# A change to a kernel

A Trainium2 kernel in raw Bass. Each change is traced through the code before it is run; then its result is given, and at the end why.

## The reference

~~~python
import numpy as np
import jax
import jax.numpy as jnp
def _softmax(x, axis=-1):
    return jax.nn.softmax(x, axis=axis)
def _gelu(x):
    return jax.nn.gelu(x, approximate=True)
def _silu(x):
    return jax.nn.silu(x)
def _sigmoid(x):
    return jax.nn.sigmoid(x)
def _layernorm(x, axis=-1, eps=1e-05):
    m = jnp.mean(x, axis=axis, keepdims=True)
    v = jnp.var(x, axis=axis, keepdims=True)
    return (x - m) / jnp.sqrt(v + eps)
def _scatter_add(tgt, idx, src, axis=0):
    return tgt.at[idx].add(src)
def _segment_sum(src, seg, n):
    return jax.ops.segment_sum(src, seg, n)
kernel_name = 'mk_macaron_d1_jaxref_r8_92c561'
def setup_inputs(seed: int=0):
    np.random.seed(seed)
    _w = jnp.asarray
    def _L0_attn_setup():
        import jax, jax.numpy as jnp
        import numpy as np
        B, L, D_INNER, N_STATE, DT_RANK = (2, 128, 256, 16, 64)
        key = jax.random.key(seed)
        k0, k1, k2, k3 = jax.random.split(key, 4)
        x = jax.random.normal(k0, (B, L, D_INNER), dtype=jnp.float32)
        W_x = jax.random.normal(k1, (DT_RANK + 2 * N_STATE, D_INNER), dtype=jnp.float32) * 0.02
        W_dt = jax.random.uniform(k2, (D_INNER, DT_RANK), minval=-0.1, maxval=0.1, dtype=jnp.float32)
        inv_dt_min = float(np.log(np.expm1(0.001)))
        inv_dt_max = float(np.log(np.expm1(0.1)))
        b_dt = jax.random.uniform(k3, (D_INNER,), minval=inv_dt_min, maxval=inv_dt_max, dtype=jnp.float32)
        A_log = jnp.log(jnp.broadcast_to(jnp.arange(1, N_STATE + 1, dtype=jnp.float32), (D_INNER, N_STATE)))
        D = jnp.ones((D_INNER,), dtype=jnp.float32)
        return {'x': x, 'W_x': W_x, 'W_dt': W_dt, 'b_dt': b_dt, 'A_log': A_log, 'D': D}
    _L0_attn_in = _L0_attn_setup()
    def _L0_ffn_setup():
        import jax, jax.numpy as jnp
        import numpy as np
        SEQ, BS, D, F, E = (128, 2, 256, 256, 8)
        key = jax.random.key(seed)
        ks = jax.random.split(key, 8)
        s = 0.02
        return {'hidden_states': jax.random.normal(ks[0], (SEQ, BS, D), jnp.float32), 'router_w': jax.random.normal(ks[1], (D, E), jnp.float32) * s, 'gate_w': jax.random.normal(ks[2], (E, D, F), jnp.float32) * s, 'up_w': jax.random.normal(ks[3], (E, D, F), jnp.float32) * s, 'down_w': jax.random.normal(ks[4], (E, F, D), jnp.float32) * s, 'shared_gate_w': jax.random.normal(ks[5], (D, F), jnp.float32) * s, 'shared_up_w': jax.random.normal(ks[6], (D, F), jnp.float32) * s, 'shared_down_w': jax.random.normal(ks[7], (F, D), jnp.float32) * s}
    _L0_ffn_in = _L0_ffn_setup()
    _d = {'L0_attn_x': _L0_attn_in['x'], 'L0_attn_W_x': _L0_attn_in['W_x'], 'L0_attn_W_dt': _L0_attn_in['W_dt'], 'L0_attn_b_dt': _L0_attn_in['b_dt'], 'L0_attn_A_log': _L0_attn_in['A_log'], 'L0_attn_D': _L0_attn_in['D'], 'L0_ffn_router_w': _L0_ffn_in['router_w'], 'L0_ffn_gate_w': _L0_ffn_in['gate_w'], 'L0_ffn_up_w': _L0_ffn_in['up_w'], 'L0_ffn_down_w': _L0_ffn_in['down_w'], 'L0_ffn_shared_gate_w': _L0_ffn_in['shared_gate_w'], 'L0_ffn_shared_up_w': _L0_ffn_in['shared_up_w'], 'L0_ffn_shared_down_w': _L0_ffn_in['shared_down_w']}
    _x0 = _d['L0_attn_x']
    _d['L0_attn_x'] = jax.random.normal(jax.random.fold_in(jax.random.key(seed), 1), (4, 512, 256), dtype=_x0.dtype)
    del _x0
    return _d
def reference(L0_attn_x, L0_attn_W_x, L0_attn_W_dt, L0_attn_b_dt, L0_attn_A_log, L0_attn_D, L0_ffn_router_w, L0_ffn_gate_w, L0_ffn_up_w, L0_ffn_down_w, L0_ffn_shared_gate_w, L0_ffn_shared_up_w, L0_ffn_shared_down_w):
    def _L0_attn_ref(x, W_x, W_dt, b_dt, A_log, D):
        import jax, jax.numpy as jnp
        import numpy as np
        B, L, D_INNER, N_STATE, DT_RANK = (2, 128, 256, 16, 64)
        R = W_dt.shape[1]
        N = A_log.shape[1]
        x_proj = x @ W_x.T
        dt_x, Bm, Cm = jnp.split(x_proj, [R, R + N], axis=-1)
        dt = jax.nn.softplus(dt_x @ W_dt.T + b_dt)
        A = -jnp.exp(A_log)
        dA = jnp.exp(jnp.einsum('bld,dn->bldn', dt, A))
        dBx = jnp.einsum('bld,bln,bld->bldn', dt, Bm, x)
        def step(h, inp):
            dA_t, dBx_t, C_t = inp
            h = dA_t * h + dBx_t
            y_t = jnp.einsum('bdn,bn->bd', h, C_t)
            return (h, y_t)
        h0 = jnp.zeros((x.shape[0], x.shape[2], N), dtype=jnp.float32)
        _, ys = jax.lax.scan(step, h0, (dA.swapaxes(0, 1), dBx.swapaxes(0, 1), Cm.swapaxes(0, 1)))
        y = ys.swapaxes(0, 1) + x * D
        return y
    def _L0_ffn_ref(hidden_states, router_w, gate_w, up_w, down_w, shared_gate_w, shared_up_w, shared_down_w):
        import jax, jax.numpy as jnp
        import numpy as np
        SEQ, BS, D, F, E = (128, 2, 256, 256, 8)
        S, B, Dm = hidden_states.shape
        x = hidden_states.reshape(-1, Dm)
        logits = x @ router_w
        expert_idx = jnp.argmax(logits, axis=-1)
        score = jax.nn.sigmoid(jnp.max(logits, axis=-1))
        xs = x * score[:, None]
        n_experts = router_w.shape[1]
        out = jnp.zeros_like(x)
        for e in range(n_experts):
            m = (expert_idx == e)[:, None]
            xe = jnp.where(m, xs, 0.0)
            h = jax.nn.silu(xe @ gate_w[e]) * (xe @ up_w[e])
            out = out + jnp.where(m, h @ down_w[e], 0.0)
        shared = jax.nn.silu(x @ shared_gate_w) * (x @ shared_up_w) @ shared_down_w
        return (out + shared).reshape(S, B, Dm)
    x = L0_attn_x
    x = x + 0.5 * _L0_ffn_ref(_layernorm(x, axis=-1), L0_ffn_router_w, L0_ffn_gate_w, L0_ffn_up_w, L0_ffn_down_w, L0_ffn_shared_gate_w, L0_ffn_shared_up_w, L0_ffn_shared_down_w)
    x = x + _L0_attn_ref(_layernorm(x, axis=-1), L0_attn_W_x, L0_attn_W_dt, L0_attn_b_dt, L0_attn_A_log, L0_attn_D)
    x = x + 0.5 * _L0_ffn_ref(_layernorm(x, axis=-1), L0_ffn_router_w, L0_ffn_gate_w, L0_ffn_up_w, L0_ffn_down_w, L0_ffn_shared_gate_w, L0_ffn_shared_up_w, L0_ffn_shared_down_w)
    return x
_drawn_inputs = setup_inputs
def setup_inputs(seed=0):
    import zlib
    import numpy as np
    out = dict(_drawn_inputs(seed))
    spreads = {'L0_attn_D': (1.0, 0.2)}
    factors = {'L0_attn_W_x': 4.722,
     'L0_attn_W_dt': 8.0,
     'L0_attn_b_dt': 7.197,
     'L0_attn_A_log': 6.79,
     'L0_ffn_router_w': 8.0,
     'L0_ffn_gate_w': 8.0,
     'L0_ffn_up_w': 8.0,
     'L0_ffn_down_w': 8.0,
     'L0_ffn_shared_gate_w': 4.54,
     'L0_ffn_shared_up_w': 4.483,
     'L0_ffn_shared_down_w': 4.482}
    for name, (base, spread) in spreads.items():
        noise = np.random.default_rng([zlib.crc32(name.encode()), seed]).standard_normal(out[name].shape)
        drawn = base * np.exp(spread * noise) if base else spread * noise
        out[name] = jnp.asarray(drawn.astype(out[name].dtype))
    for name, factor in factors.items():
        out[name] = (out[name] * factor).astype(out[name].dtype)
    return out
~~~

## The kernel

This version passes the check below. Parts that the changes do not touch are left out, as marked.

~~~python
from contextlib import ExitStack
import concourse.bass as bass
from concourse import mybir
ALU = mybir.AluOpType
ACT = mybir.ActivationFunctionType
AX = mybir.AxisListType
F32 = mybir.dt.float32
BF16 = mybir.dt.bfloat16
I32 = mybir.dt.int32
U32 = mybir.dt.uint32
P = 128
LN_EPS = 1e-5
def macaron_kernel(nc, x, w_xT, w_dtT, b_dt, a_log, d_skip, router_w, gate_w, up_w, down_w,
                   sh_gate_w, sh_up_w, sh_down_w, out):
    BATCH, L, D = x.shape
    E, _, F = gate_w.shape
    R = w_dtT.shape[0]
    N = a_log.shape[1]
    KC = D // P
    LT = L // P
    GT = BATCH * LT
    TOK = GT * P
    RUNS = 2
    NR = GT + E - 1
    WIDE = (D + 2, 2 * D + 2)
    XR = 7
    AHEAD = 3
    RING = 4
    TURNS = 3
    STATES = BATCH * N
    BY_DVE = (((2, 2, 2, 1, 1, 2, 2, 2, 0, 0, 0, 1, 0, 1, 0, 1),) + ((1, 1, 2, 1, 1, 2, 2, 2, 0, 0, 0, 1, 0, 1, 0, 1),) * 2
              + ((1, 1, 2, 1, 1, 1, 1, 0, 1, 1, 1, 0, 1, 1, 1, 1),))
    ROUTES = (4, 8, 13)
    DRAINS = (10, 16, 19)
    SHARED = E
    assert D == F == KC * P and L == 512 and GT == 16 and E == 8 and NR == 23 and N == 16
    x_rows = x.rearrange("b l d -> (b l) d").rearrange("(t p) d -> p t d", p=P)
    rows = [nc.dram_tensor(f"rows{r}", [TOK, WIDE[r]], F32, kind="Internal").ap() for r in range(RUNS)]
    row_tiles = [t.rearrange("(t p) w -> p t w", p=P) for t in rows]
    rest = nc.dram_tensor("rest", [TOK, D], F32, kind="Internal").ap()
    rest_tiles = rest.rearrange("(t p) d -> p t d", p=P)
    token_out = nc.dram_tensor("token_out", [TOK, D], F32, kind="Internal").ap()
    c_dram = nc.dram_tensor("c_dram", [BATCH, N, L], F32, kind="Internal").ap()
    out_flat = out.rearrange("b l d -> (b l) d")
    token_out_tiles = token_out.rearrange("(t p) d -> p t d", p=P)
    with ExitStack() as ctx:
        def sb(name, shape, dt=F32):
            return ctx.enter_context(nc.sbuf_tensor(name, shape, dt))
        def sem(name):
            return ctx.enter_context(nc.semaphore(name))
        x_sb = sb("x_sb", [P, GT, D])
        xn_no = sb("xn_no", [P, GT, D + 2])
        xnT = sb("xnT", [P, KC, TOK])
        w_gu = sb("w_gu", [P, KC, E + 1, 2 * F])
        w_dn = sb("w_dn", [P, KC, E + 1, D])
        w_rt = sb("w_rt", [P, KC, E])
# ... lines 57 to 66 left out
        before = sb("before", [P, P], BF16)
# ... lines 68 to 82 left out
        cand = sb("cand", [P, GT, E])
        first = sb("first", [P, GT])
        onehot = sb("onehot", [P, E, GT], BF16)
        score = sb("score", [P, 3, GT])
        upto = sb("upto", [P, E, GT])
        over = sb("over", [P, E, GT])
        n_tiles = sb("n_tiles", [P, E])
        tiles_upto = sb("tiles_upto", [P, E])
        ones_e = sb("ones_e", [P, E])
        start_e = sb("start_e", [P, 2, E])
        slot_m = sb("slot_m", [P, 4, E, GT])
        slot_f = sb("slot_f", [P, GT])
        place = sb("place", [P, 3, GT])
        row_f = sb("row_f", [P, 2, NR])
        row_token = sb("row_token", [P, NR], U32)
        past = slot_m[:, 0:2].rearrange("p c e i -> p (c e i)")[:, 0:NR * E].rearrange("p (j e) -> p j e", e=E)
        expert_f = sb("expert_f", [P, NR])
        expert = sb("expert", [P, NR], I32)
        w_exp = sb("w_exp", [P, KC, L])
        tt = sb("tt", [P, 2, 4, P])
        th = sb("th", [P, 2, F])
        q_sb = sb("q_sb", [P, 2, F])
        h_sb = sb("h_sb", [P, 2, F])
        y_sb = sb("y_sb", [P, 4, D])
        da = sb("da", [P, RING, KC, L])
        hs = sb("hs", [P, RING, KC, L])
        dbx_t = sb("dbx_t", [P, TURNS, LT, D])
        gs = sb("gs", [P, 2, KC, L])
        c_sb = sb("c_sb", [P, RING, L])
        xn = xn_no[:, :, 0:D]
        sh_th = hs[:, 0]
        sh_q = hs[:, 1]
        sh_h = gs
        xr = da[:].rearrange("p u k t -> p (u k t)")[:, 0:XR * WIDE[1]].rearrange("p (u w) -> p u w", u=XR)
        of_place = dbx_t[:, 0].rearrange("p i d -> p (i d)").bitcast(BF16).rearrange("p (i q) -> p i q", i=GT)
        here = dbx_t[:, 2].rearrange("p i d -> p (i d)")[:, 0:GT * NR].rearrange("p (i j) -> p i j", i=GT)
# ... lines 119 to 125 left out
        pair = [ctx.enter_context(nc.psum_tensor(f"bank{2 * i}", [P, 2, 512], F32)) for i in range(4)]
        bank = [pair[i // 2][:, i % 2, :] for i in range(8)]
        H = bank[0:2]
        T, Y = bank[2], bank[3]
        YA = bank[6:8]
        YS = bank[4:6]
        DBX = (pair[0], pair[2])
        YR = (Y, YS[0])
        SEQ = [b[:, 0:2 * NR].rearrange("p (c j) -> p c j", c=2) for b in (YA[0], T)]
        B_T = Y[:, 0:BATCH * LT * N].rearrange("p (b i n) -> p b i n", b=BATCH, i=LT)
        LG = [b.rearrange("p (i e) -> p i e", e=E) for b in (YS[0][:, 0:GT * E], Y[:, 256:256 + GT * E])]
        RANKS = (YS[1][:, 0:E * GT], Y[:, 0:E * GT])
        COUNTS = (YS[1][:, E * GT:2 * E * GT], Y[:, E * GT:2 * E * GT])
        x_in = [sem(f"x_in{b}") for b in range(BATCH)]
        small_in = sem("small_in")
        a_log_in = sem("a_log_in")
        router_in = sem("router_in")
        shared_in = sem("shared_in")
        experts_in = sem("experts_in")
        consts = sem("consts")
        pool_chain = sem("pool_chain")
        dve_chain = sem("dve_chain")
        ln_stats, ln_rstd, ln_xn, ln_tp, ln_xnT = (sem(f"ln_{s}") for s in ("stats", "rstd", "xn", "tp", "xnT"))
        rt_logits, rt_top, rt_exp, rt_onehot, rt_count, rt_read, rt_expert, rt_score, rt_place, rt_seq, rt_ids = (
            sem(f"rt_{s}") for s in ("logits", "top", "exp", "onehot", "count", "read", "expert", "score", "place", "seq",
                                     "ids"))
        sh_gu, sh_tanh, sh_mul, sh_hidden, sh_y, sh_x = (
            sem(f"sh_{s}") for s in ("gu", "tanh", "mul", "hidden", "y", "x"))
        ff_gu, ff_tanh, ff_mul, ff_hidden, ff_tp, ff_tpc, ff_y, ff_yc = (
            sem(f"ff_{s}") for s in ("gu", "tanh", "mul", "hidden", "tp", "tpc", "y", "yc"))
        ff_in = [sem(f"ff_in{u}") for u in range(XR)]
        rest_in = [sem(f"rest_in{u}") for u in range(XR)]
        ff_out = [sem(f"ff_out{u}") for u in range(4)]
        xn_out = sem("xn_out")
        rest_out = sem("rest_out")
        rows_full = sem("rows_full")
        xr_set = sem("xr_set")
        da_zero = sem("da_zero")
        back_in = [sem(f"back_in{b}") for b in range(BATCH)]
        back_x = sem("back_x")
        a_ready = sem("a_ready")
        pj_all, pj_copy, pj_bt, pj_btc, pj_z, pj_abs, pj_max, pj_exp, pj_w, pj_rest, pj_ln, pj_sum, pj_dt, pj_tp, pj_dtx = (
            sem(f"pj_{s}") for s in ("all", "copy", "bt", "btc", "z", "abs", "max", "exp", "w", "rest", "ln", "sum", "dt", "tp",
                                     "dtx"))
        c_rows = sem("c_rows")
        c_in = [sem(f"c_in{u}") for u in range(RING)]
        sc_da, sc_act, sc_dve, sc_dbx, sc_h, sc_g, sc_tp, sc_x = (
            sem(f"sc_{s}") for s in ("da", "act", "dve", "dbx", "h", "g", "tp", "x"))
        sc_last = sem("sc_last")
        def pj_bank(b, k):
            return YA[k] if b == 0 else T
        def turn_bank(c, q):
            return ((T, Y), (T, H[0] if q < 2 else T), (T, T))[c][q % 2]
        def shared_banks(r, b, fo):
            return (H[0], H[1]) if fo == 0 else (YS[0], YS[1]) if r == 1 or b == 3 else (T, Y)
        def hidden_rows(r, b):
            return sg_h if (r, b) == (0, 3) else sh_h[:, b % 2]
        def shared_out(r, q):
            return YA[q % 2] if r == 1 or q // 2 == 3 else YS[q % 2]
        def states_by(engine, s):
            return sum(engine in (("dve",) if v else ()) + (("act",) if v < LT else ()) for v in sum(BY_DVE, ())[0:s])
        def last_one(s):
            return s == STATES - 1
        def seq(b):
            return slice((b % 2) * L, (b % 2 + 1) * L)
        block = ctx.enter_context(nc.Block())
        def uses(u):
            return len(range(u, NR, 4))
        def xr_uses(u):
            return len(range(u, NR, XR))
        @block.sync
        def _(sp):
            def rows_of(b):
                return slice(b * LT, (b + 1) * LT)
            for b in range(BATCH):
                sp.dma_start(x_sb[:, rows_of(b), :], x_rows[:, rows_of(b), :]).then_inc(x_in[b], 16)
                if b == 0:
                    sp.dma_start(w_rt[:], router_w.rearrange("(k p) e -> p k e", p=P)).then_inc(router_in, 16)
            sp.dma_start(w_gu[:, :, SHARED, 0:F], sh_gate_w.rearrange("(k p) f -> p k f", p=P)).then_inc(shared_in, 16)
            sp.dma_start(w_gu[:, :, SHARED, F:], sh_up_w.rearrange("(k p) f -> p k f", p=P)).then_inc(shared_in, 16)
            sp.dma_start(w_dn[:, :, SHARED, :], sh_down_w.rearrange("(k p) f -> p k f", p=P)).then_inc(shared_in, 16)
            for k in range(KC):
                for w, lo in ((gate_w, 0), (up_w, F)):
                    sp.dma_start(w_gu[:, k, 0:E, lo:lo + F],
                                 w[:, k * P:(k + 1) * P, :].rearrange("e p f -> p e f")).then_inc(experts_in, 16)
                sp.dma_start(w_dn[:, k, 0:E, :],
                             down_w[:, k * P:(k + 1) * P, :].rearrange("e p f -> p e f")).then_inc(experts_in, 16)
            sp.dma_start(w_x[:], w_xT.rearrange("(k p) r -> p k r", p=P)).then_inc(small_in, 16)
            sp.dma_start(w_dt[:], w_dtT).then_inc(small_in, 16)
            sp.dma_start(b_sb[:], b_dt).then_inc(small_in, 16)
            sp.dma_start(d_sb[:], d_skip).then_inc(small_in, 16)
            sp.dma_start(a_in[:], a_log.rearrange("(k p) n -> p k n", p=P)).then_inc(a_log_in, 16)
            def xn_rows(r):
                sp.wait_ge(rt_score, r + 1)
                for b in range(BATCH):
                    sp.dma_start(row_tiles[0][:, rows_of(b), :], xn_no[:, rows_of(b), :]).then_inc(xn_out, 16)
                for b in range(BATCH if r == 1 else 0):
                    sp.dma_start(row_tiles[1][:, rows_of(b), 0:D + 2], xn_no[:, rows_of(b), :]).then_inc(rows_full, 16)
            def rest_rows(b):
                sp.wait_ge(sh_x, GT // 2 + LT // 2 * (b + 1))
                sp.dma_start(rest_tiles[:, rows_of(b), :], x_sb[:, rows_of(b), :]).then_inc(rest_out, 16)
                sp.dma_start(row_tiles[1][:, rows_of(b), D + 2:], x_sb[:, rows_of(b), :]).then_inc(rows_full, 16)
            def rows_out(b):
                sp.wait_ge(pj_copy, b + 1)
                sp.dma_start(c_dram[b], proj[R + N:]).then_inc(c_rows, 16)
            def c_load(s):
                if s % N == 0:
                    sp.wait_ge(c_rows, 16 * (s // N + 1))
                if s >= RING:
                    sp.wait_ge(sc_g, s - RING + 1)
                sp.dma_start(c_sb[:, s % RING, :], c_dram[s // N, s % N:s % N + 1, :].to_broadcast([P, L])).then_inc(c_in[s % RING], 16)
            xn_rows(0)
            for u in range(4):
                sp.wait_ge(ff_out[u], 16 * uses(u))
            for b in range(BATCH):
                sp.dma_start(xn[:, rows_of(b), :], token_out_tiles[:, rows_of(b), :]).then_inc(back_in[b], 16)
            rows_out(0)
            for s in range(STATES):
                c_load(s)
                if s % N == 2 and s + N < STATES:
                    rows_out(s // N + 1)
            xn_rows(1)
            for b in range(BATCH):
                rest_rows(b)
            for u in range(4):
                sp.wait_ge(ff_out[u], 16 * uses(u) * RUNS)
        @block.gpsimd
        def _(pool):
            chain = [0]
            def link(ins):
                chain[0] += 1
                ins.then_inc(pool_chain, 1)
                pool.wait_ge(pool_chain, chain[0])
            nc.gpsimd.memset(ident[:], 0.0)
            nc.gpsimd.memset(neg_half[:], -0.5)
# ... lines 261 to 268 left out
            nc.gpsimd.iota(col_no[:], [[1, P]], base=0, channel_multiplier=0, allow_small_or_imprecise_dtypes=True)
            link(nc.gpsimd.iota(part_no[:], [[0, 1]], base=0, channel_multiplier=1, allow_small_or_imprecise_dtypes=True))
            nc.gpsimd.affine_select(out=ident[:], in_=ident[:], compare_op=ALU.not_equal, fill=1.0, base=0,
                                    pattern=[[-1, P]], channel_multiplier=1)
            nc.gpsimd.affine_select(out=before[:], in_=before[:], compare_op=ALU.is_gt, fill=0.0, base=0,
                                    pattern=[[1, P]], channel_multiplier=-1)
            nc.gpsimd.memset(keep[:, :, 0:1], 0.0).then_inc(consts, 1)
            def rstd_of(c, b):
                tiles = slice(b * LT, (b + 1) * LT)
                pool.wait_ge(ln_stats, BATCH * c + b + 1)
                link(nc.gpsimd.tensor_scalar(var_eps[:, tiles], mv[:, tiles, 1], 1.0, LN_EPS, ALU.mult, ALU.add))
                nc.gpsimd.tensor_tensor(rstd[:, tiles], var_eps[:, tiles], neg_half[:], ALU.pow).then_inc(ln_rstd, 1)
            def normalise(c, b):
                pool.wait_ge(ln_rstd, BATCH * c + b + 1)
                for i in range(LT * b, LT * (b + 1)):
                    nc.gpsimd.tensor_scalar(xn[:, i], x_sb[:, i, :], mv[:, i, 0:1], rstd[:, i:i + 1],
                                            ALU.subtract, ALU.mult).then_inc(ln_xn, 1)
            def experts(r):
                rows_back = (token_out, out_flat)[r]
                def gather(j, lo, hi, source, done):
                    u = j % XR
                    nc.gpsimd.indirect_dma_start(
                        out=xr[:, u, lo:hi], out_offset=None, in_=source,
                        in_offset=bass.IndirectOffsetOnAxis(ap=row_token[:, j:j + 1], axis=0),
                        bounds_check=TOK - 1, oob_is_err=False).then_inc(done[u], 16)
                pool.wait_ge(rt_ids, r + 1)
                pool.wait_ge(xn_out, 16 * BATCH * (r + 1))
                if r == 0:
                    pool.wait_ge(xr_set, 1)
                else:
                    pool.wait_ge(sc_h, STATES)
                for j in range(XR):
                    gather(j, 0, WIDE[0], rows[0], ff_in)
                if r == 1:
                    pool.wait_ge(rest_out, 16 * BATCH)
                    for j in range(XR):
                        gather(j, WIDE[0], WIDE[1], rest, rest_in)
                    pool.wait_ge(rows_full, 16 * 2 * BATCH)
                for j in range(NR):
                    pool.wait_ge(ff_yc, NR * r + j + 1)
                    nc.gpsimd.indirect_dma_start(
                        out=rows_back, out_offset=bass.IndirectOffsetOnAxis(ap=row_token[:, j:j + 1], axis=0),
                        in_=y_sb[:, j % 4, :], in_offset=None, bounds_check=TOK - 1, oob_is_err=False).then_inc(ff_out[j % 4], 16)
                    if j + XR < NR:
                        gather(j + XR, 0, WIDE[r], rows[r], ff_in)
                    if r == 1 and j in DRAINS:
                        nc.gpsimd.drain()
                if r == 0:
                    nc.gpsimd.drain()
            def combine(b):
                pool.wait_ge(sh_x, LT // 2 * (b + 1))
                pool.wait_ge(back_in[b], 16)
                tiles = slice(LT * b, LT * (b + 1))
                nc.gpsimd.tensor_tensor(x_sb[:, tiles], xn[:, tiles], x_sb[:, tiles], ALU.add).then_inc(back_x, 1)
            def scan(b):
                for n in range(N):
                    s = N * b + n
                    if last_one(s):
                        continue
                    pool.wait_ge(sc_h, s + 1)
                    pool.wait_ge(c_in[s % RING], 16 * (s // RING + 1))
                    if s >= 2:
                        pool.wait_ge(sc_tp, s - 1)
                    nc.gpsimd.tensor_tensor(gs[:, s % 2], hs[:, s % RING], c_sb[:, s % RING].unsqueeze(1).to_broadcast([P, KC, L]),
                                            ALU.mult).then_inc(sc_g, 1)
                    if b == 0 and n == 4:
                        combine(BATCH - 1)
# ... lines 336 to 342 left out
            for b in range(BATCH):
                rstd_of(0, b)
            nc.gpsimd.memset(xr, 0.0).then_inc(xr_set, 1)
            experts(0)
            nc.gpsimd.memset(da[:, :, :, 0:1], 0.0).then_inc(da_zero, 1)
            pool.wait_ge(small_in, 16 * 4)
            pool.wait_ge(consts, 1)
            for k in range(KC):
                nc.gpsimd.tensor_scalar(d_diag[:, k, :], ident[:], d_sb[:, k:k + 1], None, ALU.mult).then_inc(consts, 1)
            for b in range(BATCH - 1):
                rstd_of(1, b)
# ... lines 354 to 359 left out
        def _(act):
            def ln_copy(c, q):
                act.wait_ge(ln_tp, (GT // 2) * c + q + 1)
                src = turn_bank(c, q).rearrange("p (i k t) -> p i k t", i=2, k=KC)
                dst = xnT[:, :, 2 * q * P:(2 * q + 2) * P].rearrange("p k (i t) -> p i k t", i=2)
                nc.scalar.activation(dst, src, ACT.Copy).then_inc(ln_xnT, 1)
            def ln_copies(c, b):
                for q in range(2 * b, 2 * b + 2):
                    ln_copy(c, q)
            def shared_tanh(r, b, fo):
                u = 2 * BATCH * r + 2 * b + fo
                act.wait_ge(sh_gu, u + 1)
                if u >= 2:
                    act.wait_ge(sh_mul, u - 1)
                nc.scalar.activation(sh_th[:, u % 2], shared_banks(r, b, fo)[0], ACT.Tanh, scale=0.5).then_inc(sh_tanh, 1)
            def routed(r):
                def tanh(j):
                    act.wait_ge(ff_gu, NR * r + j + 1)
                    if r > 0 or j >= 2:
                        act.wait_ge(ff_mul, NR * r + j - 1)
                    nc.scalar.activation(th[:, j % 2], H[j % 2][:, 0:F], ACT.Tanh, scale=xr[:, j % XR, D:D + 1]).then_inc(ff_tanh, 1)
                def copy(j, lo=0, hi=4):
                    act.wait_ge(ff_tp, (NR + 2) * r + j + 2)
                    nc.scalar.activation(tt[:, (j + 1) % 2, lo:hi], T[:, lo * P:hi * P].rearrange("p (a t) -> p a t", t=P),
                                         ACT.Copy).then_inc(ff_tpc, 1)
# ... lines 385 to 389 left out
            def route(r):
                act.wait_ge(rt_top, r + 1)
                nc.scalar.activation(score[:, 0], top[:], ACT.Exp, scale=-1.0).then_inc(rt_exp, 1)
            def project_copy(b):
                act.wait_ge(pj_all, b + 1)
                if b > 0:
                    act.wait_ge(c_rows, 16 * b)
                    act.wait_ge(pj_bt, b)
                nc.scalar.activation(proj, pj_bank(b, 0)[0:R + 2 * N, :], ACT.Copy).then_inc(pj_copy, 1)
            def project_abs(b, k):
                act.wait_ge(pj_z, KC * b + k + 1)
                if b > 0:
                    act.wait_ge(pj_rest, KC * b)
                nc.scalar.activation(w_exp[:, k], pj_bank(b, k), ACT.Abs, bias=b_sb[:, k:k + 1]).then_inc(pj_abs, 1)
                nc.scalar.activation(dt_sb[:, k, seq(b)], pj_bank(b, k), ACT.Relu, bias=b_sb[:, k:k + 1]).then_inc(pj_max, 1)
            def project_exp(b):
                act.wait_ge(pj_abs, KC * (b + 1))
                nc.scalar.activation(w_exp[:], w_exp[:], ACT.Exp, scale=-1.0).then_inc(pj_exp, 1)
            def project_ln(b):
                act.wait_ge(pj_exp, b + 1)
                if b > 0:
                    act.wait_ge(pj_sum, KC * b)
                nc.scalar.activation(log_w, w_exp[:], ACT.Ln, bias=1.0).then_inc(pj_ln, 1)
            def decay(s):
                if s >= RING:
                    act.wait_ge(sc_h, s - RING + 1)
                for k in range(KC):
                    nc.scalar.activation(da[:, s % RING, k, 1:L], dt_sb[:, k, seq(s // N)][:, 1:L], ACT.Exp,
                                         scale=a_neg[:, k, s % N:s % N + 1]).then_inc(sc_da, 1)
# ... lines 419 to 430 left out
            def ahead(s):
                if s % N == 0:
                    act.wait_ge(pj_dt, KC * (s // N + 1))
                decay(s)
                outer(s)
# ... lines 436 to 499 left out
        def _(pe):
# ... lines 501 to 520 left out
            def ln_batch(c, b):
                for q in range(2 * b, 2 * b + 2):
                    ln_transposes(c, q)
            def route(r, b):
                c = 2 * r
                if r == 1:
                    pe.wait_ge(sc_dve, states_by("dve", min(N * (BATCH - 1) + (ROUTES + (N,))[b] + 3, STATES)))
                pe.wait_ge(ln_xnT, (GT // 2) * c + 2 * b + 2)
                for i in range(LT * b, LT * (b + 1)):
                    for k in range(KC):
                        last = nc.tensor.matmul(LG[r][:, i, :], xnT[:, k, i * P:(i + 1) * P], w_rt[:, k, :],
                                                start=(k == 0), stop=(k == KC - 1))
                last.then_inc(rt_logits, 1)
            def count(r):
                pe.wait_ge(rt_onehot, r + 1)
                flat = onehot[:].rearrange("p e i -> p (e i)")
                nc.tensor.matmul(RANKS[r], before[:], flat, start=True, stop=True)
                nc.tensor.matmul(COUNTS[r], ones[:], flat, start=True, stop=True).then_inc(rt_count, 1)
            def sequence(r):
                for i in range(GT):
                    if i % (GT // 2) == 0:
                        pe.wait_ge(rt_place, 2 * r + 1 + i // (GT // 2))
                    last = nc.tensor.matmul(SEQ[r].rearrange("p c j -> p (c j)"), of_place[:, i, :], ids[:, i].rearrange("p c j -> p (c j)"),
                                            start=(i == 0), stop=(i == GT - 1))
                last.then_inc(rt_seq, 1)
            def shared_down(r, b, halves=(0, 1)):
# ... lines 547 to 549 left out
                if (r, b) == (0, 2):
                    pe.wait_ge(ff_yc, NR)
                if (r, b) == (0, 3):
                    pe.wait_ge(pj_dtx, 2)
# ... lines 554 to 564 left out
            def shared_gate_up(r, b, fo):
# ... lines 566 to 571 left out
                if (r, b) == (0, 2):
                    pe.wait_ge(ff_yc, NR)
                if (r, b) == (0, 3):
                    pe.wait_ge(ln_xnT, GT // 2 + 2)
# ... lines 576 to 582 left out
            def routed(r):
                def gate_up(j):
                    e = pe.value_load(expert[0:1, j:j + 1], min_val=0, max_val=E - 1)
                    pe.wait_ge(ff_tpc, (NR + 2) * r + j + 1)
                    if j >= 2:
                        pe.wait_ge(ff_hidden, NR * r + j - 1)
                    for k in range(KC):
                        last = nc.tensor.matmul(H[j % 2][:, :], tt[:, j % 2, 2 + k], w_gu[:, k, bass.ds(e, 1), :].squeeze(1),
                                                start=(k == 0), stop=(k == KC - 1))
                    last.then_inc(ff_gu, 1)
                def turn(j):
# ... lines 594 to 599 left out
                    if j + 1 < NR:
                        u = (j + 1) % XR
                        pe.wait_ge(ff_in[u], 16 * (xr_uses(u) * r + (j + 1) // XR + 1))
                        for k in range(KC):
                            last = nc.tensor.transpose(T[:, (2 + k) * P:(3 + k) * P], xr[:, u, k * P:(k + 1) * P], ident[:])
                    last.then_inc(ff_tp, 1)
                def down(j):
                    e = pe.value_load(expert[0:1, j:j + 1], min_val=0, max_val=E - 1)
                    pe.wait_ge(ff_tpc, (NR + 2) * r + j + 3)
                    if j >= 2:
                        pe.wait_ge(ff_yc, NR * r + j - 1)
                    elif j == 1:
                        pe.wait_ge(sh_x, (4, GT)[r])
                    for k in range(KC):
                        last = nc.tensor.matmul(YR[j % 2][:, 0:D], tt[:, j % 2, k], w_dn[:, k, bass.ds(e, 1), :].squeeze(1),
                                                start=(k == 0), stop=(k == KC - 1))
                    last.then_inc(ff_y, 1)
# ... lines 617 to 629 left out
            def project(b):
                lo = b * L
                pe.wait_ge(ln_xnT, GT // 2 + 2 * b + 2)
                if b > 0:
                    pe.wait_ge(ln_xnT, (GT // 2 + 6, GT // 2 + 6, GT + 2)[b - 1])
                    pe.wait_ge(pj_dtx, 2 * b)
                for k in range(KC):
                    mm = nc.tensor.matmul(pj_bank(b, 0)[0:R + 2 * N, :], w_x[:, k, :], xnT[:, k, lo:lo + L], start=(k == 0), stop=(k == KC - 1))
                mm.then_inc(pj_all, 1)
            def project_bt(b):
                pe.wait_ge(pj_copy, b + 1)
                if b == 0:
                    pe.wait_ge(sh_hidden, 6)
                else:
                    pe.wait_ge(sc_dve, states_by("dve", N * (b - 1) + 4 + 3))
                for i in range(LT):
                    mm = nc.tensor.transpose(B_T[:, b, i, :], proj[R:R + N, i * P:(i + 1) * P], ident[R:R + N, R:R + N])
                mm.then_inc(pj_bt, 1)
            def project_z(b, k):
                pe.wait_ge(pj_copy, b + 1)
                if b > 0 and k > 0:
                    pe.wait_ge(pj_max, KC * b + k)
                if (b, k) == (2, 0):
                    pe.wait_ge(ln_xnT, GT)
                nc.tensor.matmul(pj_bank(b, k), w_dt[:, k * P:(k + 1) * P], proj[0:R], start=True, stop=True).then_inc(pj_z, 1)
            def turn_dt(b, h):
                pe.wait_ge(pj_dt, KC * (b + 1))
                if b > 0 and h > 0:
                    pe.wait_ge(pj_dtx, 2 * b + h)
                dst = YA[h] if b == 0 else T
                for i in range(2):
                    for k in range(KC):
                        lo = (b % 2) * L + (2 * h + i) * P
                        mm = nc.tensor.transpose(dst[:, (i * KC + k) * P:(i * KC + k + 1) * P], dt_sb[:, k, lo:lo + P], ident[:])
                mm.then_inc(pj_tp, 1)
            def turn_dbx(s):
# ... lines 666 to 676 left out
                mm.then_inc(sc_dbx, 1)
            def add(s):
                if s == 0:
                    pe.wait_ge(sh_x, GT // 2)
# ... lines 681 to 692 left out
            def skip(b):
                lo = b * L
                if b == 0:
                    pe.wait_ge(consts, 1 + KC)
                for k in range(KC):
                    for i in range(LT):
                        nc.tensor.matmul(YA[k][:, i * P:(i + 1) * P], xnT[:, k, lo + i * P:lo + (i + 1) * P], d_diag[:, k, :],
                                         start=False, stop=False, skip_group_check=True)
# ... lines 701 to 793 left out
        def _(dve):
            chain = [0]
            def link(ins):
                chain[0] += 1
                ins.then_inc(dve_chain, 1)
                dve.wait_ge(dve_chain, chain[0])
            def stats_of(c, b):
                for i in range(LT * b, LT * (b + 1)):
                    last = nc.vector.bn_stats(stats[:, i], x_sb[:, i, :])
                link(last)
                for i in range(LT * b, LT * (b + 1)):
                    last = nc.vector.bn_aggr(mv[:, i], stats[:, i])
                last.then_inc(ln_stats, 1)
            def normalise(c, b):
                dve.wait_ge(ln_stats, BATCH * c + b + 1)
                dve.wait_ge(ln_rstd, BATCH * c + b + 1)
                for i in range(LT * b, LT * (b + 1)):
                    nc.vector.tensor_scalar(xn[:, i], x_sb[:, i, :], mv[:, i, 0:1], rstd[:, i:i + 1],
                                            ALU.subtract, ALU.mult).then_inc(ln_xn, 1)
            def shared_hidden(r, b, fo):
                u = 2 * BATCH * r + 2 * b + fo
                dve.wait_ge(sh_tanh, u + 1)
                gate, up = shared_banks(r, b, fo)
                nc.vector.scalar_tensor_tensor(out=sh_q[:, fo], in0=sh_th[:, fo], scalar=1.0, in1=gate,
                                               op0=ALU.add, op1=ALU.mult).then_inc(sh_mul, 1)
                dve.wait_ge(sh_mul, u + 1)
                nc.vector.tensor_tensor(hidden_rows(r, b)[:, fo], sh_q[:, fo], up, ALU.mult).then_inc(sh_hidden, 1)
            def route(r):
                dve.wait_ge(rt_logits, BATCH * (r + 1))
# ... lines 823 to 838 left out
                nc.vector.scalar_tensor_tensor(out=xn_no[:, :, D + 1], in0=score[:, 2], scalar=0.25, in1=score[:, 2],
                                               op0=ALU.mult, op1=ALU.mult).then_inc(rt_score, 1)
                if r == 1:
                    shared_hidden(1, 1, 1)
                dve.wait_ge(rt_count, r + 1)
                RANK, COUNT = (t[r].rearrange("p (e i) -> p e i", e=E) for t in (RANKS, COUNTS))
# ... lines 845 to 848 left out
                link(nc.vector.tensor_tensor(over[:], upto[:, :, GT - 1:GT].to_broadcast([P, E, GT]),
                                             tile_first[:].unsqueeze(1).to_broadcast([P, E, GT]), ALU.is_gt))
                nc.vector.tensor_tensor(slot_m[:, 1], slot_m[:, 0], RANK, ALU.add).then_inc(rt_read, 1)
                link(nc.vector.tensor_reduce(n_tiles[:], over[:], AX.X, ALU.add))
                link(nc.vector.tensor_tensor_scan(tiles_upto[:], ones_e[:], n_tiles[:], 0.0, ALU.mult, ALU.add))
                link(nc.vector.tensor_tensor(start_e[:, 0], tiles_upto[:], n_tiles[:], ALU.subtract))
                link(nc.vector.tensor_scalar(start_e[:, 1], start_e[:, 0], float(P), None, ALU.mult))
                link(nc.vector.tensor_tensor(slot_m[:, 2], slot_m[:, 1], start_e[:, 1].unsqueeze(2).to_broadcast([P, E, GT]), ALU.add))
                link(nc.vector.tensor_tensor(slot_m[:, 3], slot_m[:, 2], onehot[:], ALU.mult))
                link(nc.vector.tensor_reduce(slot_f[:], slot_m[:, 3].rearrange("p e i -> p i e"), AX.X, ALU.add))
                shared_hidden(*((0, 0, 1), (1, 2, 0))[r])
                link(nc.vector.tensor_scalar(place[:, 0], slot_f[:], 1.0 / P, -(P / 2 - 0.5) / P, ALU.mult, ALU.add))
                link(nc.vector.tensor_scalar(place[:, 1], place[:, 0], 1.5 * 2.0 ** 23, -1.5 * 2.0 ** 23, ALU.add, ALU.add))
                link(nc.vector.scalar_tensor_tensor(out=place[:, 2], in0=place[:, 1], scalar=-float(P), in1=slot_f[:],
                                                    op0=ALU.mult, op1=ALU.add))
                link(nc.vector.tensor_tensor(here, tile_no[:].unsqueeze(1).to_broadcast([P, GT, NR]),
                                             place[:, 1].unsqueeze(2).to_broadcast([P, GT, NR]), ALU.is_equal))
                nc.vector.tensor_tensor(ids[:, :, 0], here, tile_one[:].unsqueeze(2).to_broadcast([P, GT, NR]), ALU.mult)
                nc.vector.tensor_scalar(ids[:, :, 1], here, part_no[:, 0:1], None, ALU.mult)
                for half in range(2):
                    some = slice(half * GT // 2, (half + 1) * GT // 2)
                    nc.vector.tensor_tensor(of_place[:, some], col_no[:].unsqueeze(1).to_broadcast([P, GT // 2, P]),
                                            place[:, 2, some].unsqueeze(2).to_broadcast([P, GT // 2, P]),
                                            ALU.is_equal).then_inc(rt_place, 1)
                link(nc.vector.tensor_tensor(past, tiles_upto[:].unsqueeze(1).to_broadcast([P, NR, E]),
                                             tile_no[:].unsqueeze(2).to_broadcast([P, NR, E]), ALU.is_le))
                link(nc.vector.tensor_reduce(expert_f[:], past, AX.X, ALU.add))
                nc.vector.tensor_scalar(expert[:], expert_f[:], float(E - 1), None, ALU.min).then_inc(rt_expert, 1)
            def row_ids(r):
                dve.wait_ge(rt_seq, r + 1)
                link(nc.vector.tensor_scalar(row_f[:, 0], SEQ[r][:, 0], float(P), -float(P), ALU.mult, ALU.add))
                link(nc.vector.tensor_tensor(row_f[:, 1], row_f[:, 0], SEQ[r][:, 1], ALU.add))
                link(nc.vector.tensor_scalar(row_f[:, 0], row_f[:, 1], 0.0, float(2 * TOK), ALU.is_lt, ALU.mult))
                nc.vector.tensor_tensor(row_token[:], row_f[:, 1], row_f[:, 0], ALU.add).then_inc(rt_ids, 1)
            def shared_result(r, b, halves=(0, 1)):
                for q in (2 * b + h for h in halves):
                    dve.wait_ge(sh_y, (GT // 2) * r + q + 1)
                    rows = x_sb[:, 2 * q:2 * q + 2]
                    nc.vector.scalar_tensor_tensor(out=rows, in0=shared_out(r, q).rearrange("p (i d) -> p i d", i=2), scalar=0.25,
                                                   in1=rows, op0=ALU.mult, op1=ALU.add).then_inc(sh_x, 1)
            def routed(r):
                def hidden(j):
                    u = j % 2
                    dve.wait_ge(ff_tanh, NR * r + j + 1)
                    nc.vector.scalar_tensor_tensor(out=q_sb[:, u], in0=th[:, u], scalar=1.0, in1=H[u][:, 0:F],
                                                   op0=ALU.add, op1=ALU.mult).then_inc(ff_mul, 1)
                    dve.wait_ge(ff_mul, NR * r + j + 1)
                    if j >= 2:
                        dve.wait_ge(ff_tp, (NR + 2) * r + j + 1)
                    nc.vector.tensor_tensor(h_sb[:, u], q_sb[:, u], H[u][:, F:], ALU.mult).then_inc(ff_hidden, 1)
                def result(j):
                    u = j % 4
                    dve.wait_ge(ff_y, NR * r + j + 1)
                    if r > 0 or j >= 4:
                        dve.wait_ge(ff_out[u], 16 * (uses(u) * r + j // 4))
                    if r == 1 and j < XR:
                        dve.wait_ge(rest_in[j], 16)
                    if r == 0:
                        nc.vector.tensor_scalar(y_sb[:, u], YR[j % 2][:, 0:D], xr[:, j % XR, D + 1:D + 2], None,
                                                ALU.mult).then_inc(ff_yc, 1)
                    else:
                        nc.vector.scalar_tensor_tensor(out=y_sb[:, u], in0=YR[j % 2][:, 0:D], scalar=xr[:, j % XR, D + 1:D + 2],
                                                       in1=xr[:, j % XR, D + 2:], op0=ALU.mult, op1=ALU.add).then_inc(ff_yc, 1)
                for j in range(NR):
                    hidden(j)
                    if j >= 2:
                        result(j - 2)
                result(NR - 2)
                result(NR - 1)
            def combine(b):
                dve.wait_ge(sh_x, LT // 2 * (b + 1))
                dve.wait_ge(back_in[b], 16)
                tiles = slice(LT * b, LT * (b + 1))
                nc.vector.tensor_tensor(x_sb[:, tiles], xn[:, tiles], x_sb[:, tiles], ALU.add).then_inc(back_x, 1)
            def project_bt(b):
                dve.wait_ge(pj_bt, b + 1)
                nc.vector.tensor_copy(b_t[:, b], B_T[:, b]).then_inc(pj_btc, 1)
            def project_w(b, k):
                if k == 0:
                    dve.wait_ge(pj_exp, b + 1)
                    dve.wait_ge(pj_max, KC * (b + 1))
                elif b > 0:
                    dve.wait_ge(pj_dt, KC * b + 1)
                nc.vector.tensor_scalar(pj_bank(b, k), w_exp[:, k], 1.0, -1.0, ALU.add, ALU.add).then_inc(pj_w, 1)
                dve.wait_ge(pj_w, KC * b + k + 1)
                nc.vector.tensor_tensor(pj_bank(b, k), w_exp[:, k], pj_bank(b, k), ALU.subtract).then_inc(pj_rest, 1)
            def project_dt(b, k):
                dve.wait_ge(pj_ln, b + 1)
                dve.wait_ge(pj_rest, KC * b + k + 1)
                nc.vector.tensor_tensor(pj_bank(b, k), log_w[:, k], pj_bank(b, k), ALU.add).then_inc(pj_sum, 1)
                dve.wait_ge(pj_sum, KC * b + k + 1)
                nc.vector.tensor_tensor(dt_sb[:, k, seq(b)], pj_bank(b, k), dt_sb[:, k, seq(b)], ALU.add).then_inc(pj_dt, 1)
            def project_dtx(b, h):
                dve.wait_ge(pj_tp, 2 * b + h + 1)
                src = (YA[h] if b == 0 else T).rearrange("p (i d) -> p i d", i=2)
                nc.vector.tensor_tensor(dtx_t[:, b % 2, 2 * h:2 * h + 2, :], src, xn[:, LT * b + 2 * h:LT * b + 2 * h + 2, :],
                                        ALU.mult).then_inc(pj_dtx, 1)
            def outer(s):
                b, n = divmod(s, N)
# ... lines 948 to 956 left out
                nc.vector.tensor_tensor(dbx_t[:, s % TURNS, LT - mine:, :], dtx_t[:, b % 2, LT - mine:, :],
                                        B_T[:, b, LT - mine:, n:n + 1].to_broadcast([P, mine, D]), ALU.mult).then_inc(sc_dve, 1)
            def scan(b):
                more = b + 1 < BATCH
                for n in range(N):
# ... lines 962 to 971 left out
                    nc.vector.tensor_tensor_scan(hs[:, s % RING].rearrange(flat), da[:, s % RING].rearrange(flat),
                                                 DBX[s % 2][:, :, :].rearrange(flat), 0.0, ALU.mult, ALU.add).then_inc(sc_h, 1)
                    if b == 0 and n in (1, 2):
                        shared_result(0, 3, (n - 1,))
# ... lines 976 to 993 left out
            def last_product():
                dve.wait_ge(sc_h, STATES)
                dve.wait_ge(c_in[(STATES - 1) % RING], 16 * ((STATES - 1) // RING + 1))
                dve.wait_ge(sc_dbx, STATES)
                for k in range(KC):
                    nc.vector.tensor_tensor(last[:, k], hs[:, (STATES - 1) % RING, k], c_sb[:, (STATES - 1) % RING],
                                            ALU.mult).then_inc(sc_last, 1)
            def add_y(b):
                dve.wait_ge(sc_tp, N * (b + 1))
                for k in range(KC):
                    rows = x_sb[:, b * LT:(b + 1) * LT, k * P:(k + 1) * P]
                    nc.vector.tensor_tensor(rows, rows, YA[k].rearrange("p (i d) -> p i d", i=LT), ALU.add).then_inc(sc_x, 1)
            for b in range(BATCH):
                dve.wait_ge(x_in[b], 16)
# ... lines 1008 to 1064 left out
_NAMES = ['x', 'W_x', 'W_dt', 'b_dt', 'A_log', 'D', 'router_w', 'gate_w', 'up_w', 'down_w',
          'shared_gate_w', 'shared_up_w', 'shared_down_w']
def kernel(**inputs):
# ... lines 1068 to 1072 left out
    for name in _NAMES:
# ... lines 1074 to 1081 left out
        args.append(nc.dram_tensor("in_" + name, a.shape, mybir.dt.from_np(a.dtype), kind="ExternalInput").ap())
    shape = np.asarray(inputs["L0_attn_x"]).shape
    out = nc.dram_tensor("out", shape, F32, kind="ExternalOutput").ap()
# ... lines 1085 to 1088 left out
~~~

## The check

Each version is built for the chip and then run in the instruction-level simulator with its race detector on. The run must end, and the outputs must be finite and agree with the reference within bounds. A version can fail by a data race, a semaphore race, a deadlock, NaN or inf, wrong values, a read of memory that it has not written, or a refusal by the build. The simulator fills memory that was never written with NaN and refuses most reads of bytes that still belong to an earlier tile.

## Change 1, to the kernel above

~~~diff
--- before.py
+++ after.py
@@ -22,7 +22,7 @@
     TOK = GT * P
     RUNS = 2
     NR = GT + E - 1
-    WIDE = (D + 2, 2 * D + 2)
+    WIDE = (D + 2, 2 * D + 4)
     XR = 7
     AHEAD = 3
     RING = 4
@@ -37,8 +37,7 @@
     x_rows = x.rearrange("b l d -> (b l) d").rearrange("(t p) d -> p t d", p=P)
     rows = [nc.dram_tensor(f"rows{r}", [TOK, WIDE[r]], F32, kind="Internal").ap() for r in range(RUNS)]
     row_tiles = [t.rearrange("(t p) w -> p t w", p=P) for t in rows]
-    rest = nc.dram_tensor("rest", [TOK, D], F32, kind="Internal").ap()
-    rest_tiles = rest.rearrange("(t p) d -> p t d", p=P)
+    half_rows = rows[1].rearrange("t (h w) -> (t h) w", h=2)
     token_out = nc.dram_tensor("token_out", [TOK, D], F32, kind="Internal").ap()
     c_dram = nc.dram_tensor("c_dram", [BATCH, N, L], F32, kind="Internal").ap()
     out_flat = out.rearrange("b l d -> (b l) d")
@@ -95,6 +94,7 @@
         place = sb("place", [P, 3, GT])
         row_f = sb("row_f", [P, 2, NR])
         row_token = sb("row_token", [P, NR], U32)
+        row_half = sb("row_half", [P, 2, XR], U32)
         past = slot_m[:, 0:2].rearrange("p c e i -> p (c e i)")[:, 0:NR * E].rearrange("p (j e) -> p j e", e=E)
         expert_f = sb("expert_f", [P, NR])
         expert = sb("expert", [P, NR], I32)
@@ -158,7 +158,6 @@
         ff_out = [sem(f"ff_out{u}") for u in range(4)]
         xn_out = sem("xn_out")
         rest_out = sem("rest_out")
-        rows_full = sem("rows_full")
         xr_set = sem("xr_set")
         da_zero = sem("da_zero")
         back_in = [sem(f"back_in{b}") for b in range(BATCH)]
@@ -218,13 +217,10 @@
             def xn_rows(r):
                 sp.wait_ge(rt_score, r + 1)
                 for b in range(BATCH):
-                    sp.dma_start(row_tiles[0][:, rows_of(b), :], xn_no[:, rows_of(b), :]).then_inc(xn_out, 16)
-                for b in range(BATCH if r == 1 else 0):
-                    sp.dma_start(row_tiles[1][:, rows_of(b), 0:D + 2], xn_no[:, rows_of(b), :]).then_inc(rows_full, 16)
+                    sp.dma_start(row_tiles[r][:, rows_of(b), 0:D + 2], xn_no[:, rows_of(b), :]).then_inc(xn_out, 16)
             def rest_rows(b):
                 sp.wait_ge(sh_x, GT // 2 + LT // 2 * (b + 1))
-                sp.dma_start(rest_tiles[:, rows_of(b), :], x_sb[:, rows_of(b), :]).then_inc(rest_out, 16)
-                sp.dma_start(row_tiles[1][:, rows_of(b), D + 2:], x_sb[:, rows_of(b), :]).then_inc(rows_full, 16)
+                sp.dma_start(row_tiles[1][:, rows_of(b), D + 2:2 * D + 2], x_sb[:, rows_of(b), :]).then_inc(rest_out, 16)
             def rows_out(b):
                 sp.wait_ge(pj_copy, b + 1)
                 sp.dma_start(c_dram[b], proj[R + N:]).then_inc(c_rows, 16)
@@ -285,12 +281,12 @@
                                             ALU.subtract, ALU.mult).then_inc(ln_xn, 1)
             def experts(r):
                 rows_back = (token_out, out_flat)[r]
-                def gather(j, lo, hi, source, done):
+                def gather(j, lo, hi, source, done, row):
                     u = j % XR
                     nc.gpsimd.indirect_dma_start(
                         out=xr[:, u, lo:hi], out_offset=None, in_=source,
-                        in_offset=bass.IndirectOffsetOnAxis(ap=row_token[:, j:j + 1], axis=0),
-                        bounds_check=TOK - 1, oob_is_err=False).then_inc(done[u], 16)
+                        in_offset=bass.IndirectOffsetOnAxis(ap=row, axis=0),
+                        bounds_check=source.shape[0] - 1, oob_is_err=False).then_inc(done[u], 16)
                 pool.wait_ge(rt_ids, r + 1)
                 pool.wait_ge(xn_out, 16 * BATCH * (r + 1))
                 if r == 0:
@@ -298,19 +294,18 @@
                 else:
                     pool.wait_ge(sc_h, STATES)
                 for j in range(XR):
-                    gather(j, 0, WIDE[0], rows[0], ff_in)
+                    gather(j, 0, WIDE[0], (rows[0], half_rows)[r], ff_in, (row_token[:, j:j + 1], row_half[:, 0, j:j + 1])[r])
                 if r == 1:
                     pool.wait_ge(rest_out, 16 * BATCH)
                     for j in range(XR):
-                        gather(j, WIDE[0], WIDE[1], rest, rest_in)
-                    pool.wait_ge(rows_full, 16 * 2 * BATCH)
+                        gather(j, WIDE[0], WIDE[1], half_rows, rest_in, row_half[:, 1, j:j + 1])
                 for j in range(NR):
                     pool.wait_ge(ff_yc, NR * r + j + 1)
                     nc.gpsimd.indirect_dma_start(
                         out=rows_back, out_offset=bass.IndirectOffsetOnAxis(ap=row_token[:, j:j + 1], axis=0),
                         in_=y_sb[:, j % 4, :], in_offset=None, bounds_check=TOK - 1, oob_is_err=False).then_inc(ff_out[j % 4], 16)
                     if j + XR < NR:
-                        gather(j + XR, 0, WIDE[r], rows[r], ff_in)
+                        gather(j + XR, 0, WIDE[r], rows[r], ff_in, row_token[:, j + XR:j + XR + 1])
                     if r == 1 and j in DRAINS:
                         nc.gpsimd.drain()
                 if r == 0:
@@ -879,7 +874,13 @@
                 link(nc.vector.tensor_scalar(row_f[:, 0], SEQ[r][:, 0], float(P), -float(P), ALU.mult, ALU.add))
                 link(nc.vector.tensor_tensor(row_f[:, 1], row_f[:, 0], SEQ[r][:, 1], ALU.add))
                 link(nc.vector.tensor_scalar(row_f[:, 0], row_f[:, 1], 0.0, float(2 * TOK), ALU.is_lt, ALU.mult))
-                nc.vector.tensor_tensor(row_token[:], row_f[:, 1], row_f[:, 0], ALU.add).then_inc(rt_ids, 1)
+                if r == 0:
+                    nc.vector.tensor_tensor(row_token[:], row_f[:, 1], row_f[:, 0], ALU.add).then_inc(rt_ids, 1)
+                else:
+                    link(nc.vector.tensor_tensor(row_f[:, 1], row_f[:, 1], row_f[:, 0], ALU.add))
+                    for h in range(2):
+                        nc.vector.tensor_scalar(row_half[:, h], row_f[:, 1, 0:XR], 2.0, float(h), ALU.mult, ALU.add)
+                    nc.vector.tensor_copy(row_token[:], row_f[:, 1]).then_inc(rt_ids, 1)
             def shared_result(r, b, halves=(0, 1)):
                 for q in (2 * b + h for h in halves):
                     dve.wait_ge(sh_y, (GT // 2) * r + q + 1)
@@ -908,7 +909,7 @@
                                                 ALU.mult).then_inc(ff_yc, 1)
                     else:
                         nc.vector.scalar_tensor_tensor(out=y_sb[:, u], in0=YR[j % 2][:, 0:D], scalar=xr[:, j % XR, D + 1:D + 2],
-                                                       in1=xr[:, j % XR, D + 2:], op0=ALU.mult, op1=ALU.add).then_inc(ff_yc, 1)
+                                                       in1=xr[:, j % XR, D + 2:2 * D + 2], op0=ALU.mult, op1=ALU.add).then_inc(ff_yc, 1)
                 for j in range(NR):
                     hidden(j)
                     if j >= 2:
~~~

### Trace

1. Hunks in order.
 - `WIDE[1]` goes from 514 to 516, which alters the width of `rows[1]` and of an `xr` slot.
 - `rest` and `rest_tiles` go; `half_rows` is a [4096, 258] view of `rows[1]`.
 - New SBUF tensor `row_half`, [P, 2, 7] U32.
 - Semaphore `rows_full` goes.
 - `xn_rows(r)` writes columns 0:258 of `row_tiles[r]`; `rest_rows` writes columns 258:514 of `row_tiles[1]`.
 - `gather` takes an offset operand and a bound from `source.shape[0] - 1`.
 - The first seven gathers of run 1 read `half_rows` with `row_half[:, 0]`, the next seven with `row_half[:, 1]`; the wait on `rows_full` goes.
 - `row_ids(1)` builds `row_half`, then `row_token`.
 - `result` reads `xr[:, ., D + 2:2 * D + 2]`.

2. Shapes. `xr` flattens `da`, 4*2*512 = 4096 elements per partition, and takes 7*516 = 3612, so it fits. Slot 6 spans 3096..3611. In run 0, `gather(j, 0, WIDE[0], ...)` fills 258 columns, and `memset(xr, 0.0)` covers the wider view. Other names for `da` may lie in lines 119 to 125, which are left out. `row_half` adds 56 bytes per partition; the total cannot be formed.

3. Is the half-row view indexed correctly? Element (t, c) of `rows[1]` lies at 516t + c. Row 2t of `half_rows` starts at 516t and covers columns 0..257, which hold xn and its two extra columns. Row 2t+1 starts at 516t + 258 and covers columns 258..515. The destination `xr[:, u, 258:516]` is 258 wide and matches. The residual lands at 258..513, exactly the slice `D + 2:2 * D + 2` that `result` reads.

4. Does the offset scale by the view's row? The scatter uses `out_flat`, itself a rearranged view of a 3-D tensor, and must step 256 elements per token in passing code. A [4096, 258] contiguous view would step 258 by the same shape arithmetic.

5. Indices. A live token t = 0 gives 0 and 1; t = 1000 gives 2000 and 2001; t = 2047 gives 4094 and 4095, and the bound is 4095. For an empty place, `row_f[:, 0]` was -128 and the sum -128, so the correction adds 4096, giving 3968. `row_token` 3968 exceeds 2047, and halves 7936 and 7937 exceed 4095, so both are skipped. All are exact in fp32. `tensor_scalar` into an integer tile already occurs for `expert`, so the operand form is used by the kernel.

6. Is `row_half` visible to Pool? Inside `row_ids(1)` the in-place sum is held by `link`, so both `tensor_scalar` writes and the `tensor_copy` read a finished `row_f[:, 1]`. The two `row_half` writes carry no increment; the copy after them does. The Trainium skill says the VectorE queue is strict FIFO and that a held-back pipeline separates successive operations, and the copy's increment comes on its completion. Pool then waits `pool.wait_ge(rt_ids, r + 1)` before any use. Only run 1 writes `row_half`, so nothing earlier is overwritten. This closes.

7. Do the removed waits leave a hole? `xn_out` receives 4*16 in run 0 and 4*16 in run 1; Pool waits 128 before the even-half gathers, so columns 0:258 have landed. `rest_out` receives 4*16; Pool waits 64 before the odd-half gathers, so columns 258:514 have landed. The refill gathers of whole rows, from j = 0 (tile 7) to j = 15 (tile 22), come after both waits on the same queue. Nothing else names `rows_full` in the printed lines. In run 1 `rows[0]` is no longer rewritten, which removes a hazard.

8. Does the first set of gathers conflict with `rest_rows`? After `xn_out` >= 128 and `sc_h` >= 64, Pool reads even rows of `half_rows`, while SP may be writing columns 258:514 of the same tensor, released by `sh_x`. Nothing orders the two. By bytes, an even row covers 0..257 only, so the real accesses are disjoint. A checker that took an indirect source as the whole view would see an overlap across two queues; previously the sources were separate tensors, `rows[0]` and `rest`. The printed lines do not settle which extent counts, so this remains a risk and not a finding.

9. Who writes every byte that the odd-half gather reads? Row 2t+1 covers columns 258..515. The writers of `rows[1]` are `row_tiles[1][:, ..., 0:D + 2]`, columns 0..257, and `row_tiles[1][:, ..., D + 2:2 * D + 2]`, columns 258..513. Columns 514 and 515 have no writer in the printed code: `rows1` is an Internal tensor, and the old code had no such columns. Each live row therefore brings two never-written words. For tile 0, `gather(0, 258, 516, half_rows, ...)` with t = 5 reads row 11, elements 2838..3095; the last two, 3094 and 3095, are `rows[1][5, 514:516]`. The whole-row refills read the same columns, from tile 7 to tile 22.

10. Where do those words go? They land in `xr[:, u, 514:516]`. `result` stops at 514, `tanh` reads column 256, and the transposes read 0..255. So no arithmetic operand takes them and the output values are unaffected. The read by the DMA itself is still a read of memory the kernel never wrote, whose fill is NaN, and it occurs on every schedule.

11. Remaining: `result` for tiles below 7 waits `rest_in[j]` >= 16, still one increment per slot. `ff_in` counts are one gather per tile, 4 or 3 per slot in each run, unchanged. The scatter still uses `row_token`, full tokens, in both runs. The partition offsets of slots shift, but every user goes through `xr`.

12. Weighing. Indexing, counts and ordering close. The certain irregularity is the two pad columns read by the odd-half gathers and by the refills, with no writer. Whether a copied but unused NaN pad is refused is the main doubt; if it is not, the values are right. The possible overlap of step 8 ranks behind it because its bytes are disjoint. The forecast is a refusal at the read of unwritten pad words, with a substantial chance that the pads go unnoticed and the version passes.

Verdict before the run: it reads memory that it has not written, or goes out of bounds (chance of passing: 39 in 100).

### Result

The version produced NaN or inf.

~~~text
NonfiniteError: rows1 has 256 nan elements, 0.7751937984496124% of the runs that the gather moves
~~~

## Trying a fix

Step 9 found this: columns 514 and 515 of `rows1` have no writer. One odd-half gather moves 128 runs of 258 words, with two pads each: 256 NaN, and 256/33024 is the reported 0.775%. A repair must write both pads before that gather; this also covers the whole-row refills.

~~~diff
--- before.py
+++ after.py
@@ -219,4 +219,6 @@
                 for b in range(BATCH):
                     sp.dma_start(row_tiles[r][:, rows_of(b), 0:D + 2], xn_no[:, rows_of(b), :]).then_inc(xn_out, 16)
+                if r == 1:
+                    sp.dma_start(row_tiles[1][:, :, 2 * D + 2:], xn_no[:, :, D:]).then_inc(xn_out, 16)
             def rest_rows(b):
                 sp.wait_ge(sh_x, GT // 2 + LT // 2 * (b + 1))
@@ -289,5 +291,5 @@
                         bounds_check=source.shape[0] - 1, oob_is_err=False).then_inc(done[u], 16)
                 pool.wait_ge(rt_ids, r + 1)
-                pool.wait_ge(xn_out, 16 * BATCH * (r + 1))
+                pool.wait_ge(xn_out, 16 * (BATCH * (r + 1) + r))
                 if r == 0:
                     pool.wait_ge(xr_set, 1)
~~~

The added DMA copies the two finite columns of `xn_no`, already released by `rt_score`, into the pads of all 2048 rows. Pool waits for 64 in run 0 and 144 in run 1, every increment issued, so odd halves and refills read written words. No tensor or semaphore is added. The open risks are the overlap of step 8 and any wait on `xn_out` in left-out lines. Chance of passing: 77 in 100.

The patched version passed the check.

The run confirms the cause: with the two columns written, no fault shows. It was not run on a chip. The patch cures the fault for the check, at a price: the even-half gathers also wait for the pad copy, which they never read. Both hunks ran together only, so the changed `xn_out` count is not proven alone. "finite columns" leans on left-out lines for column 256. No other place needs mending.

## Why change 1 failed

The deciding rule comes from the message: every word that a gather moves must be finite, even one that no instruction later uses. Never-written memory holds the simulator's NaN fill, so a pad needs a writer. Before the change there were no pads: `rest` and the 514-wide `rows1` were fully written. No arithmetic reads the pads, as step 10 shows, so the patch changes no value that the kernel uses; it only makes the moved words finite.

On a chip. Only the checker objects to this; by the code and the pages no harm to the result on a chip follows (not run).

The trace in hindsight. Step 9 decided it. Step 12's "a refusal at the read of unwritten pad words" is worded differently from the message, which reports the moved NaN as non-finite elements; its main doubt is settled, for an unused NaN pad stops the run.

Step 6 is false where it says "a held-back pipeline separates successive operations": the Trainium skill's VectorE page calls that gap no data-visibility fence and says that an instruction that is not held starts earlier. The conclusion about `row_half` did not fail in the patched version.

Step 4 rested on analogy with `out_flat`, and step 2 left the aliases of `da` open; the patched version passed with both as they were. The unordered accesses of step 8 remain in it too, and the race detector accepted them; by bytes they are disjoint, as that step says.

To carry over. When a change adds words to a tensor that a gather reads, as padding does here, check that every word the gather moves has been written before it, including words that no instruction later uses.
